# A change to a kernel

A Trainium2 kernel in Tile for eight cores. Each change is traced through the code before it is run; then its result is given, and at the end why.

## The inputs

From the reference program:

~~~python
kernel_name = 'mk_adj_ffn_d1_adj_r2_f2d2fd'
~~~

The reference program's inputs, by name, type and shape, before any split over the cores:

~~~text
x: bfloat16 [10000, 128]
adj: bfloat16 [10000, 10000]
L0_gnn_item_feat: bfloat16 [10000, 128]
L0_gnn_W_item: bfloat16 [128, 128]
L0_gnn_b_item: bfloat16 [128]
L0_gnn_W_user: bfloat16 [128, 128]
L0_gnn_b_user: bfloat16 [128]
L0_ffn_W_ih: bfloat16 [512, 128]
L0_ffn_W_hh: bfloat16 [512, 128]
L0_ffn_b_ih: bfloat16 [512]
L0_ffn_b_hh: bfloat16 [512]
L0_ffn_W_lin: bfloat16 [2, 128]
L0_ffn_b_lin: bfloat16 [2]
L0_ffn_fw_att: bfloat16 [1, 128]
L0_ffn_bw_att: bfloat16 [1, 128]
~~~

## The kernel

This version passes the check below.

~~~python
import numpy as np
import concourse.bass as bass
import concourse.tile as tile
from concourse import mybir
from concourse.expressions_rust import smin
ACT = mybir.ActivationFunctionType
ALU = mybir.AluOpType
BF = mybir.dt.bfloat16
F32 = mybir.dt.float32
U32 = mybir.dt.uint32
L = 20
K = 64
NB = 5
TB = 4
FP = 4
NBLK = 10
STARTS = [min(63 * r, 436) for r in range(8)]
FIRST = [0] + [1] * 6 + [63 * 6 + 64 - 436]
GSC = [0.5, 0.5, 1.0, 0.5]
def input_shard_spec():
    return {}
def _tables():
    ident = np.eye(128, dtype=np.float32)
    cen = ident - 1.0 / 128
    avg = np.full((128, 128), 1.0 / 128, np.float32)
    core = np.zeros((8, 128), np.float32)
    for r in range(8):
        core[r, 0:8] = (np.arange(8) < r)
        core[r, 8:8 + K] = (np.arange(K) >= FIRST[r])
    ind = np.zeros((8, 4 * K), np.float32)
    for j in range(4):
        ind[j, j * K:(j + 1) * K] = GSC[j]
        ind[4 + j, j * K:(j + 1) * K] = GSC[j]
    return np.concatenate([ident, cen, avg], 1), core, ind
def kernel(tc, ins, outs):
    nc = tc.nc
    out = outs[0]
    V, S, G, PE, SY = nc.vector, nc.scalar, nc.gpsimd, nc.tensor, nc.sync
    sqtab, coretab, indtab = _tables()
    t_sq = nc.inline_tensor(sqtab, name="sqtab")
    t_core = nc.inline_tensor(coretab, name="coretab")
    t_ind = nc.inline_tensor(indtab, name="indtab")
    pid = SY.partition_id()
    row0 = SY.snap(smin(pid * 63, 436) * L, min_val=0, max_val=436 * L)
    pidx = SY.snap(pid, min_val=0, max_val=7)
    adjw = ins["adj"][bass.ds(row0, K * L), :]
    from contextlib import ExitStack
    with ExitStack() as es:
        cst = es.enter_context(tc.sbuf_pool(name="cst", bufs=1))
        big = es.enter_context(tc.sbuf_pool(name="big", bufs=1))
        wrk = es.enter_context(tc.sbuf_pool(name="wrk", bufs=2))
        ps_m = es.enter_context(tc.psum_pool(name="ps_m", bufs=2))
        ps_a = es.enter_context(tc.psum_pool(name="ps_a", bufs=1))
        ps_z = es.enter_context(tc.psum_pool(name="ps_z", bufs=2))
        sq = cst.tile([128, 384], F32, name="sq")
        SY.dma_start(out=sq[:], in_=t_sq[:, :])
        wnat = cst.tile([128, 10, 128], BF, name="wnat")
        SY.dma_start(out=wnat[:, 0, :], in_=ins["L0_gnn_W_item"][:, :])
        SY.dma_start(out=wnat[:, 1, :], in_=ins["L0_gnn_W_user"][:, :])
        SY.dma_start(out=wnat[:, 2:6, :], in_=ins["L0_ffn_W_ih"][:, :].rearrange("(j p) d -> p j d", p=128))
        SY.dma_start(out=wnat[:, 6:10, :], in_=ins["L0_ffn_W_hh"][:, :].rearrange("(j p) d -> p j d", p=128))
        bi = cst.tile([1, 128], BF, name="bi")
        SY.dma_start(out=bi[:], in_=ins["L0_gnn_b_item"][:].unsqueeze(0))
        Fr = big.tile([128, 40, 256], BF, name="Fr")
        feat = ins["L0_gnn_item_feat"]
        V.memset(Fr[:, 39, :], 0.0)
        for q in range(4):
            SY.dma_start(out=Fr[32 * q:32 * q + 2, 39, :],
                         in_=feat[2500 * q + 2496:2500 * q + 2500, :].rearrange("(j s) d -> j (s d)", s=2))
        for h in range(3):
            for q in range(4):
                a, b = 13 * h, 13 * h + 13
                SY.dma_start(out=Fr[32 * q:32 * q + 32, a:b, :],
                             in_=feat[2500 * q + 64 * a:2500 * q + 64 * b, :].rearrange("(c j s) d -> j c (s d)", j=32, s=2))
        xr = cst.tile([K, L * 128], BF, name="xr")
        SY.dma_start(out=xr[:], in_=ins["x"][bass.ds(row0, K * L), :].rearrange("(k t) d -> k (t d)", t=L))
        bu8 = cst.tile([128, 1], BF, name="bu8")
        SY.dma_start(out=bu8[:], in_=ins["L0_gnn_b_user"][:].unsqueeze(1))
        brow = cst.tile([8, 128], BF, name="brow")
        SY.dma_start(out=brow[0:4, :], in_=ins["L0_ffn_b_ih"][:].rearrange("(j p) -> j p", j=4))
        SY.dma_start(out=brow[4:8, :], in_=ins["L0_ffn_b_hh"][:].rearrange("(j p) -> j p", j=4))
        ind_f = cst.tile([8, 4 * K], F32, name="ind_f")
        SY.dma_start(out=ind_f[:], in_=t_ind[:, :])
        late = cst.tile([128, 8], BF, name="late")
        SY.dma_start(out=late[:, 0:2], in_=ins["L0_ffn_W_lin"][:, :].rearrange("l h -> h l"))
        SY.dma_start(out=late[:, 2:3], in_=ins["L0_ffn_fw_att"][:, :].rearrange("o h -> h o"))
        SY.dma_start(out=late[:, 3:4], in_=ins["L0_ffn_bw_att"][:, :].rearrange("o h -> h o"))
        SY.dma_start(out=late[:, 4:6], in_=ins["L0_ffn_b_lin"][:].partition_broadcast(128))
        core = cst.tile([128, 128], F32, name="core")
        SY.dma_start(out=core[:], in_=t_core[bass.ds(pidx, 1), :].squeeze(0).partition_broadcast(128))
        idb = cst.tile([128, 128], BF, name="idb")
        cen = cst.tile([128, 128], BF, name="cen")
        avg = cst.tile([128, 128], BF, name="avg")
        V.tensor_copy(idb[:], sq[:, 0:128])
        V.tensor_copy(cen[:], sq[:, 128:256])
        V.tensor_copy(avg[:], sq[:, 256:384])
        idf = sq[:, 0:128]
        ind = cst.tile([8, 4 * K], BF, name="ind")
        V.tensor_copy(ind[:], ind_f[:])
        ones = cst.tile([1, 128], BF, name="ones")
        V.memset(ones[:], 1.0)
        bi4 = cst.tile([1, 512], BF, name="bi4")
        for j in range(4):
            V.tensor_copy(bi4[:, 128 * j:128 * j + 128], bi[:])
        bu = cst.tile([128, 1], F32, name="bu")
        V.tensor_copy(bu[:], bu8[:])
        wT = cst.tile([128, 10, 128], BF, name="wT")
        for j in range(10):
            p = ps_m.tile([128, 128], BF, name="m")
            PE.transpose(p[:], wnat[:, j, :], idb[:])
            sc = 1.0
            if 2 <= j < 6:
                sc = GSC[j - 2]
            if j >= 6:
                sc = GSC[j - 6] * 0.5
            V.tensor_scalar_mul(wT[:, j, :], p[:], sc)
        hS = big.tile([128, 80, 128], BF, name="hS")
        for c4 in range(20):
            p = ps_m.tile([128, 512], BF, name="m")
            for j in range(4):
                bl = c4 * 4 + j
                PE.transpose(p[:, 128 * j:128 * j + 128], Fr[:, bl // 2, 128 * (bl % 2):128 * (bl % 2) + 128], idb[:])
            ft = wrk.tile([128, 512], BF, name="ft", bufs=3)
            V.tensor_copy(ft[:], p[:])
            hp = ps_z.tile([128, 512], F32, name="zA" if c4 % 2 else "zB")
            PE.matmul(hp[:], ones[:], bi4[:], start=True, stop=False)
            for j in range(4):
                PE.matmul(hp[:, 128 * j:128 * j + 128], ft[:, 128 * j:128 * j + 128], wT[:, 0, :], start=False, stop=(j == 3))
            S.copy(hS[:, 4 * c4:4 * c4 + 4, :].rearrange("p a d -> p (a d)"), hp[:])
        N = L * K
        xT = cst.tile([128, N], BF, name="xT")
        for g in range(5):
            p = ps_m.tile([128, 256], BF, name="m")
            for j in range(4):
                t = 4 * g + j
                PE.transpose(p[:, 64 * j:64 * j + 64], xr[:, 128 * t:128 * t + 128], idb[0:64, 0:64])
            V.tensor_copy(xT[:, 256 * g:256 * g + 256], p[:])
        onf = cst.tile([128, 128], F32, name="onf")
        V.memset(onf[:], 1.0)
        I32 = mybir.dt.int32
        def layernorm(dst, src, n):
            m = n // 128
            xc = ps_m.tile([128, n], F32, name="m")
            PE.matmul(xc[:], cen[:], src, start=True, stop=True)
            s2 = wrk.tile([128, n], BF, name="s2")
            S.activation(s2[:], xc[:], ACT.Square)
            va = ps_m.tile([128, m], F32, name="m")
            for i in range(m):
                PE.matmul(va[:, i:i + 1], s2[:, 128 * i:128 * i + 128], avg[:, 0:1], start=True, stop=True)
            nt = wrk.tile([128, 5, m], F32, name="nt")
            v, y, a, c = (nt[:, i, :] for i in range(4))
            V.tensor_scalar(v, va[:], 1e-5, None, ALU.add)
            V.tensor_scalar(y.bitcast(I32), v.bitcast(I32), 1, None, ALU.logical_shift_right)
            V.tensor_scalar(y.bitcast(I32), y.bitcast(I32), -1, 0x5f3759df, ALU.mult, ALU.add)
            for _ in range(2):
                V.tensor_tensor(a, y, y, ALU.mult)
                V.scalar_tensor_tensor(c, v, -0.5, a, ALU.mult, ALU.mult)
                V.scalar_tensor_tensor(y, c, 1.5, y, ALU.add, ALU.mult)
            dg = wrk.tile([128, n], F32, name="dg")
            rs = ps_m.tile([128, n], F32, name="m")
            for i in range(m):
                V.tensor_scalar(dg[:, 128 * i:128 * i + 128], idf, y[:, i:i + 1], None, ALU.mult)
                PE.matmul(rs[:, 128 * i:128 * i + 128], onf[:], dg[:, 128 * i:128 * i + 128], start=True, stop=True)
            rb = wrk.tile([128, n], F32, name="rb")
            S.copy(rb[:], rs[:])
            V.tensor_tensor(dst, xc[:], rb[:], ALU.mult)
        xhu = cst.tile([128, N], BF, name="xhu")
        for g in range(NB):
            layernorm(xhu[:, 256 * g:256 * g + 256], xT[:, 256 * g:256 * g + 256], 256)
        latef = cst.tile([128, 8], F32, name="latef")
        V.tensor_copy(latef[:, 0:6], late[:, 0:6])
        wl = cst.tile([128, 2, 128], BF, name="wl")
        V.memset(wl[:], 1.0)
        V.tensor_scalar(wl[:, 0, :], wl[:, 0, :], latef[:, 0:1], -1.0, ALU.mult, ALU.mult)
        V.tensor_scalar(wl[:, 1, :], wl[:, 1, :], latef[:, 1:2], None, ALU.mult)
        cc_ = cst.tile([128, 8], F32, name="cc_")
        V.tensor_scalar(cc_[:, 0:1], latef[:, 4:5], latef[:, 5:6], 2.0, ALU.subtract, ALU.mult)
        V.tensor_scalar(cc_[:, 1:2], latef[:, 2:3], latef[:, 3:4], 0.5, ALU.subtract, ALU.mult)
        V.tensor_scalar(cc_[:, 2:3], latef[:, 3:4], 0.5, None, ALU.mult)
        V.tensor_scalar(cc_[:, 3:4], latef[:, 2:3], -0.5, None, ALU.mult)
        dfw = cst.tile([128, 128], BF, name="dfw")
        V.tensor_scalar(dfw[:], idf, cc_[:, 3:4], None, ALU.mult)
        dinc = cst.tile([128, 128], F32, name="dinc")
        V.tensor_scalar(dinc[:], idf, cc_[:, 1:2], None, ALU.mult)
        xh = cst.tile([128, N], BF, name="xh")
        hE = cst.tile([128, K + 1], BF, name="hE")
        V.memset(hE[:], 0.0)
        X1p = cst.tile([128, 10, 2, K], BF, name="X1p")
        Hb = cst.tile([128, 10, 2, K], BF, name="Hb")
        W2 = cst.tile([128, 10, 2, K], BF, name="W2")
        In = cst.tile([128, 10, 2, K], F32, name="In")
        def at(tl, t, a=0, b=K):
            return tl[:, t % 10, t // 10, a:b]
        def wide_state(n, nm):
            ts = [cst.tile([128, 4 * n], F32, name=f"g{nm}{i}") for i in range(2)]
            return ts
        G1 = wide_state(K, "p")
        V.memset(G1[0][:, 3 * K:4 * K], 0.0)
        GA = wide_state(32, "a")
        GB = wide_state(32, "b")
        def step(z, n, zo, xcols, hprev, g, gn_c, hout, nm):
            if hprev is not None:
                for j in range(4):
                    PE.matmul(z[:, j * n:(j + 1) * n], wT[:, 6 + j, :], hprev, start=False, stop=(j == 3), skip_group_check=True)
            S.activation(g[:, 0:3 * n], z[:, 0:3 * n], ACT.Tanh)
            to = wrk.tile([128, n], F32, name="to" + nm)
            S.activation(to[:], z[:, 3 * n:4 * n], ACT.Tanh)
            P = wrk.tile([128, 2 * n], F32, name="P" + nm)
            V.scalar_tensor_tensor(P[:], g[:, 0:2 * n], 1.0, g[:, 2 * n:4 * n], ALU.add, ALU.mult)
            V.scalar_tensor_tensor(gn_c, P[:, n:2 * n], 0.5, P[:, 0:n], ALU.mult, ALU.add)
            tcn = wrk.tile([128, n], F32, name="tc" + nm)
            S.activation(tcn[:], gn_c, ACT.Tanh, scale=0.5)
            V.scalar_tensor_tensor(hout, to[:], 1.0, tcn[:], ALU.add, ALU.mult)
        def zpre(z, n, xcols):
            iv = ind[:, :].rearrange("p (j k) -> p j k", j=4)[:, :, 0:n]
            PE.matmul(z[:], brow[:], iv, start=True, stop=False, skip_group_check=True)
            for j in range(4):
                PE.matmul(z[:, j * n:(j + 1) * n], wT[:, 2 + j, :], xcols, start=False, stop=False, skip_group_check=True)
        hp1 = [cst.tile([128, K], BF, name=f"hp1_{i}") for i in range(2)]
        for b in range(NB):
            acc = ps_a.tile([128, 256], F32, name="acc")
            PE.matmul(acc[:], wT[:, 1, :], xhu[:, 256 * b:256 * b + 256], start=True, stop=False)
            for f in range(FP):
                f0, f1 = 640 * f, min(640 * f + 640, 2500)
                raw = big.tile([128, TB, 2, 640], BF, name="rawl" if f == FP - 1 else "raw", bufs=2 if f == FP - 1 else 4)
                if f == FP - 1:
                    G.memset(raw[:, :, :, 580:640], 0.0)
                for q in range(4):
                    for kg in range(2):
                        src = adjw[32 * L * kg:32 * L * (kg + 1), 2500 * q + f0:2500 * q + f1]
                        src = src.rearrange("(k t) f -> k t f", t=L)[:, TB * b:TB * b + TB, :]
                        SY.dma_start(out=raw[32 * q:32 * q + 32, :, kg, 0:f1 - f0], in_=src)
                tr = wrk.tile([128, 8, 640], BF, name="tr", bufs=4)
                for g in range(8):
                    V.transpose(tr[:, g, :].bitcast(U32), raw[:, g // 2, g % 2, :].bitcast(U32))
                for c in range(NBLK):
                    for s in range(2):
                        mv = tr[:, :, 64 * c:64 * c + 64].rearrange("p g (i s) -> p g i s", s=2)[:, :, :, s]
                        PE.matmul(acc[:], hS[:, 2 * (NBLK * f + c) + s, :], mv, start=False,
                                  stop=(f == FP - 1 and c == NBLK - 1 and s == 1))
            cols = slice(256 * b, 256 * b + 256)
            rl = wrk.tile([128, 256], BF, name="rl")
            S.activation(rl[:], acc[:], ACT.Relu, bias=bu[:])
            x1 = wrk.tile([128, 256], BF, name="x1")
            V.tensor_tensor(x1[:], rl[:], xT[:, cols], ALU.add)
            layernorm(xh[:, cols], x1[:], 256)
            for t in range(TB * b, TB * b + TB):
                G.tensor_copy(at(X1p, t), x1[:, K * (t - TB * b):K * (t - TB * b) + K])
            for t in range(TB * b, TB * b + TB):
                z = ps_z.tile([128, 4 * K], F32, name="zA")
                xcols = xh[:, K * t:K * t + K]
                zpre(z, K, xcols)
                hprev = None if t == 0 else hp1[(t + 1) % 2][:]
                g = G1[t % 2]
                if t < L - 1:
                    step(z, K, None, xcols, hprev, g, G1[(t + 1) % 2][:, 3 * K:4 * K], hp1[t % 2][:], "p")
                else:
                    CE = cst.tile([128, K + 1], F32, name="CE")
                    V.memset(CE[:, 0:1], 0.0)
                    step(z, K, None, xcols, hprev, g, CE[:, 1:K + 1], hE[:, 1:K + 1], "p")
        V.tensor_copy(GA[0][:, 96:128], CE[:, 0:32])
        V.tensor_copy(GB[0][:, 96:128], CE[:, 32:64])
        CF = cst.tile([128, K], F32, name="CF")
        for t in range(L):
            for n_, (GX, o) in enumerate(((GA, 0), (GB, 32))):
                nm = "ab"[n_]
                z = ps_z.tile([128, 128], F32, name="zA" if n_ == 0 else "zB")
                xcols = xh[:, K * t + o:K * t + o + 32]
                zpre(z, 32, xcols)
                hprev = hE[:, o:o + 32] if t == 0 else at(Hb, t - 1, o, o + 32)
                gn = GX[(t + 1) % 2][:, 96:128] if t < L - 1 else CF[:, o:o + 32]
                step(z, 32, None, xcols, hprev, GX[t % 2], gn, at(Hb, t, o, o + 32), nm)
            d = ps_a.tile([128, K], F32, name="d")
            PE.matmul(d[:], wl[:, 1, :], at(Hb, t), start=True, stop=False)
            PE.matmul(d[:], wl[:, 0, :], at(Hb, t), start=False, stop=True)
            V.scalar_tensor_tensor(at(W2, t), d[:], cc_[:, 0:1], at(Hb, t), ALU.is_gt, ALU.mult)
            if t == 0:
                G.tensor_copy(at(In, 0), at(W2, 0))
            else:
                G.tensor_tensor(at(In, t), at(In, t - 1), at(W2, t), ALU.add)
        tm = cst.tile([128, K], F32, name="tm")
        V.tensor_tensor(tm[:], at(In, L - 1), core[:, 8:8 + K], ALU.mult)
        sc = cst.tile([128, K], F32, name="sc")
        V.tensor_tensor_scan(sc[:], tm[:], tm[:], 0.0, ALU.add, ALU.bypass)
        pre = cst.tile([128, 2], F32, name="pre")
        V.tensor_copy(pre[:, 0:1], sc[:, K - 1:K])
        V.tensor_copy(pre[:, 1:2], sc[:, K - 1:K])
        every = cst.tile([128, 8, 2], F32, name="every")
        with tc.collective(replica_groups=[list(range(8))], shared_outs=[every[:]], sems=1) as cc:
            (recv,) = cc.sems
            cc.remote_dma_broadcast_einops(every[:], pre[:], remote_sem=recv, repeat="R p f -> S p R f")
            cc.wait_inc(recv, 16, acquire=[every[:]])
        mk = cst.tile([128, 8], F32, name="mk")
        V.tensor_tensor(mk[:], every[:, :, 0], core[:, 0:8], ALU.mult)
        st = cst.tile([128, 4], F32, name="st")
        V.reduce_sum(st[:, 0:1], mk[:], axis=mybir.AxisListType.X)
        V.reduce_sum(st[:, 1:2], every[:, :, 0], axis=mybir.AxisListType.X)
        V.tensor_scalar(st[:, 2:3], st[:, 0:1], cc_[:, 1:2], None, ALU.mult)
        V.scalar_tensor_tensor(st[:, 3:4], st[:, 1:2], cc_[:, 2:3], st[:, 2:3], ALU.mult, ALU.add)
        V.tensor_tensor(sc[:], sc[:], tm[:], ALU.subtract)
        con = cst.tile([128, 2, K], F32, name="con")
        for u in range(2):
            V.tensor_scalar(con[:, u, :], sc[:], cc_[:, 1:2], st[:, 3:4], ALU.mult, ALU.add)
        osb = cst.tile([128, 10, 128], BF, name="osb")
        pr = lambda tl, j: tl[:, j].rearrange("p u k -> p (u k)")
        for j4 in range(0, 10, 4):
            n = min(4, 10 - j4)
            po = ps_m.tile([128, 512], F32, name="m")
            for jj in range(n):
                j = j4 + jj
                o = po[:, 128 * jj:128 * jj + 128]
                PE.matmul(o, pr(X1p, j), idb[:], start=True, stop=False)
                PE.matmul(o, pr(Hb, j), idb[:], start=False, stop=False)
                PE.matmul(o, pr(W2, j), dfw[:], start=False, stop=False)
                PE.matmul(o, pr(In, j), dinc[:], start=False, stop=False)
                PE.matmul(o, con[:].rearrange("p u k -> p (u k)"), idf, start=False, stop=True)
            V.tensor_copy(osb[:, j4:j4 + n, :].rearrange("p a d -> p (a d)"), po[:, 0:128 * n])
        allo = big.tile([128, 8, 1280], BF, name="allo", tag="Fr")
        with tc.collective(replica_groups=[list(range(8))], shared_outs=[allo[:]], sems=1) as cc:
            (recv,) = cc.sems
            cc.remote_dma_broadcast_einops(allo[:], osb[:].rearrange("p a d -> p (a d)"), remote_sem=recv, repeat="R p f -> S p R f")
            cc.wait_inc(recv, 16, acquire=[allo[:]])
        for r in range(8):
            dst = out[STARTS[r] * L:(STARTS[r] + K) * L, :].rearrange("(k u j) d -> u k (j d)", k=K, u=2)
            for u in range(2):
                SY.dma_start(out=dst[u, FIRST[r]:K], in_=allo[64 * u + FIRST[r]:64 * u + 64, r, :])
~~~

## The check

Each version is built for the chip and then run in the instruction-level simulator with its race detector on. The run must end, and the outputs must be finite and agree with the reference within bounds. A version can fail by a data race, a semaphore race, a deadlock, NaN or inf, wrong values, a read of memory that it has not written, or a refusal by the build. The simulator fills memory that was never written with NaN and refuses most reads of bytes that still belong to an earlier tile. Tile gives a tile its slot at its first write; tiles of one tag take their slots in the order in which the code first writes them, while other ready work may be reordered; a deadlock over slots is found when the kernel is built.

## Change 1, to the kernel above

~~~diff
--- before.py
+++ after.py
@@ -10,10 +10,7 @@
 U32 = mybir.dt.uint32
 L = 20
 K = 64
-NB = 5
-TB = 4
-FP = 4
-NBLK = 10
+BATCH = [(4, 4), (4, 4), (4, 4), (4, 4), (2, 4), (1, 2), (1, 2)]
 STARTS = [min(63 * r, 436) for r in range(8)]
 FIRST = [0] + [1] * 6 + [63 * 6 + 64 - 436]
 GSC = [0.5, 0.5, 1.0, 0.5]
@@ -50,63 +47,92 @@
         big = es.enter_context(tc.sbuf_pool(name="big", bufs=1))
         wrk = es.enter_context(tc.sbuf_pool(name="wrk", bufs=2))
         ps_m = es.enter_context(tc.psum_pool(name="ps_m", bufs=2))
-        ps_a = es.enter_context(tc.psum_pool(name="ps_a", bufs=1))
+        ps_a = es.enter_context(tc.psum_pool(name="ps_a", bufs=2))
         ps_z = es.enter_context(tc.psum_pool(name="ps_z", bufs=2))
+        E = mybir.EngineType
+        es.enter_context(tc.manual_schedule(engines={E.PE, E.DVE, E.Activation, E.Pool, E.SP}))
+        N = L * K
+        I32 = mybir.dt.int32
+        feat = ins["L0_gnn_item_feat"]
         sq = cst.tile([128, 384], F32, name="sq")
-        SY.dma_start(out=sq[:], in_=t_sq[:, :])
+        S.dma_start(out=sq[:], in_=t_sq[:, :])
         wnat = cst.tile([128, 10, 128], BF, name="wnat")
-        SY.dma_start(out=wnat[:, 0, :], in_=ins["L0_gnn_W_item"][:, :])
-        SY.dma_start(out=wnat[:, 1, :], in_=ins["L0_gnn_W_user"][:, :])
-        SY.dma_start(out=wnat[:, 2:6, :], in_=ins["L0_ffn_W_ih"][:, :].rearrange("(j p) d -> p j d", p=128))
-        SY.dma_start(out=wnat[:, 6:10, :], in_=ins["L0_ffn_W_hh"][:, :].rearrange("(j p) d -> p j d", p=128))
+        S.dma_start(out=wnat[:, 0, :], in_=ins["L0_gnn_W_item"][:, :])
         bi = cst.tile([1, 128], BF, name="bi")
-        SY.dma_start(out=bi[:], in_=ins["L0_gnn_b_item"][:].unsqueeze(0))
+        S.dma_start(out=bi[:], in_=ins["L0_gnn_b_item"][:].unsqueeze(0))
         Fr = big.tile([128, 40, 256], BF, name="Fr")
-        feat = ins["L0_gnn_item_feat"]
-        V.memset(Fr[:, 39, :], 0.0)
-        for q in range(4):
-            SY.dma_start(out=Fr[32 * q:32 * q + 2, 39, :],
-                         in_=feat[2500 * q + 2496:2500 * q + 2500, :].rearrange("(j s) d -> j (s d)", s=2))
         for h in range(3):
             for q in range(4):
                 a, b = 13 * h, 13 * h + 13
                 SY.dma_start(out=Fr[32 * q:32 * q + 32, a:b, :],
                              in_=feat[2500 * q + 64 * a:2500 * q + 64 * b, :].rearrange("(c j s) d -> j c (s d)", j=32, s=2))
+        G.memset(Fr[:, 39, :], 0.0)
+        for q in range(4):
+            G.dma_start(out=Fr[32 * q:32 * q + 2, 39, :],
+                        in_=feat[2500 * q + 2496:2500 * q + 2500, :].rearrange("(j s) d -> j (s d)", s=2))
+        S.dma_start(out=wnat[:, 1, :], in_=ins["L0_gnn_W_user"][:, :])
+        S.dma_start(out=wnat[:, 2:6, :], in_=ins["L0_ffn_W_ih"][:, :].rearrange("(j p) d -> p j d", p=128))
+        S.dma_start(out=wnat[:, 6:10, :], in_=ins["L0_ffn_W_hh"][:, :].rearrange("(j p) d -> p j d", p=128))
         xr = cst.tile([K, L * 128], BF, name="xr")
         SY.dma_start(out=xr[:], in_=ins["x"][bass.ds(row0, K * L), :].rearrange("(k t) d -> k (t d)", t=L))
         bu8 = cst.tile([128, 1], BF, name="bu8")
-        SY.dma_start(out=bu8[:], in_=ins["L0_gnn_b_user"][:].unsqueeze(1))
+        G.dma_start(out=bu8[:], in_=ins["L0_gnn_b_user"][:].unsqueeze(1))
         brow = cst.tile([8, 128], BF, name="brow")
-        SY.dma_start(out=brow[0:4, :], in_=ins["L0_ffn_b_ih"][:].rearrange("(j p) -> j p", j=4))
-        SY.dma_start(out=brow[4:8, :], in_=ins["L0_ffn_b_hh"][:].rearrange("(j p) -> j p", j=4))
+        G.dma_start(out=brow[0:4, :], in_=ins["L0_ffn_b_ih"][:].rearrange("(j p) -> j p", j=4))
+        G.dma_start(out=brow[4:8, :], in_=ins["L0_ffn_b_hh"][:].rearrange("(j p) -> j p", j=4))
         ind_f = cst.tile([8, 4 * K], F32, name="ind_f")
-        SY.dma_start(out=ind_f[:], in_=t_ind[:, :])
+        G.dma_start(out=ind_f[:], in_=t_ind[:, :])
         late = cst.tile([128, 8], BF, name="late")
-        SY.dma_start(out=late[:, 0:2], in_=ins["L0_ffn_W_lin"][:, :].rearrange("l h -> h l"))
-        SY.dma_start(out=late[:, 2:3], in_=ins["L0_ffn_fw_att"][:, :].rearrange("o h -> h o"))
-        SY.dma_start(out=late[:, 3:4], in_=ins["L0_ffn_bw_att"][:, :].rearrange("o h -> h o"))
-        SY.dma_start(out=late[:, 4:6], in_=ins["L0_ffn_b_lin"][:].partition_broadcast(128))
+        G.dma_start(out=late[:, 0:2], in_=ins["L0_ffn_W_lin"][:, :].rearrange("l h -> h l"))
+        G.dma_start(out=late[:, 2:3], in_=ins["L0_ffn_fw_att"][:, :].rearrange("o h -> h o"))
+        G.dma_start(out=late[:, 3:4], in_=ins["L0_ffn_bw_att"][:, :].rearrange("o h -> h o"))
+        G.dma_start(out=late[:, 4:6], in_=ins["L0_ffn_b_lin"][:].partition_broadcast(128))
         core = cst.tile([128, 128], F32, name="core")
         SY.dma_start(out=core[:], in_=t_core[bass.ds(pidx, 1), :].squeeze(0).partition_broadcast(128))
+        pieces = []
+        t0 = 0
+        for b, (tb, nf) in enumerate(BATCH):
+            nb = 40 // nf
+            for f in range(nf):
+                pieces.append(dict(b=b, t0=t0, tb=tb, f=f, last=f == nf - 1, blk0=f * nb, nb=nb,
+                                   f0=64 * nb * f, f1=min(64 * nb * (f + 1), 2500), w=64 * nb))
+            t0 += tb
+        def load(p):
+            w, tb = p["w"], p["tb"]
+            raw = big.tile([128, 5120], BF, name="rawl" if p["last"] else "raw", bufs=2 if p["last"] else 4)
+            p["raw"] = raw
+            rv = raw[:, 0:tb * 2 * w].rearrange("p (t g f) -> p t g f", t=tb, g=2)
+            n = p["f1"] - p["f0"]
+            if n < w:
+                G.memset(rv[:, :, :, n:w], 0.0)
+            for q in range(4):
+                src = adjw[:, 2500 * q + p["f0"]:2500 * q + p["f1"]].rearrange("(g k t) f -> k t g f", g=2, t=L)
+                SY.dma_start(out=rv[32 * q:32 * q + 32, :, :, 0:n], in_=src[:, p["t0"]:p["t0"] + tb])
+        for p in pieces[:3]:
+            load(p)
         idb = cst.tile([128, 128], BF, name="idb")
         cen = cst.tile([128, 128], BF, name="cen")
         avg = cst.tile([128, 128], BF, name="avg")
-        V.tensor_copy(idb[:], sq[:, 0:128])
-        V.tensor_copy(cen[:], sq[:, 128:256])
-        V.tensor_copy(avg[:], sq[:, 256:384])
-        idf = sq[:, 0:128]
-        ind = cst.tile([8, 4 * K], BF, name="ind")
-        V.tensor_copy(ind[:], ind_f[:])
         ones = cst.tile([1, 128], BF, name="ones")
         V.memset(ones[:], 1.0)
+        onf = cst.tile([128, 128], F32, name="onf")
+        V.memset(onf[:], 1.0)
+        hE = cst.tile([128, K + 1], BF, name="hE")
+        V.memset(hE[:], 0.0)
+        CE = cst.tile([128, K + 1], F32, name="CE")
+        V.memset(CE[:], 0.0)
+        wl = cst.tile([128, 2, 128], BF, name="wl")
+        V.memset(wl[:], 1.0)
+        G1 = [cst.tile([128, 4 * K], F32, name=f"gp{i}") for i in range(2)]
+        V.memset(G1[0][:, 3 * K:4 * K], 0.0)
+        V.tensor_copy(idb[:], sq[:, 0:128])
+        idf = sq[:, 0:128]
         bi4 = cst.tile([1, 512], BF, name="bi4")
         for j in range(4):
             V.tensor_copy(bi4[:, 128 * j:128 * j + 128], bi[:])
-        bu = cst.tile([128, 1], F32, name="bu")
-        V.tensor_copy(bu[:], bu8[:])
         wT = cst.tile([128, 10, 128], BF, name="wT")
-        for j in range(10):
-            p = ps_m.tile([128, 128], BF, name="m")
+        def weight(j):
+            p = ps_a.tile([128, 128], BF, name="acc")
             PE.transpose(p[:], wnat[:, j, :], idb[:])
             sc = 1.0
             if 2 <= j < 6:
@@ -114,7 +140,15 @@
             if j >= 6:
                 sc = GSC[j - 6] * 0.5
             V.tensor_scalar_mul(wT[:, j, :], p[:], sc)
+        weight(0)
         hS = big.tile([128, 80, 128], BF, name="hS")
+        def feat_mm(c4, ft):
+            hp = ps_z.tile([128, 512], F32, name="zA" if c4 % 2 else "zB")
+            PE.matmul(hp[:], ones[:], bi4[:], start=True, stop=False)
+            for j in range(4):
+                PE.matmul(hp[:, 128 * j:128 * j + 128], ft[:, 128 * j:128 * j + 128], wT[:, 0, :], start=False, stop=(j == 3))
+            S.copy(hS[:, 4 * c4:4 * c4 + 4, :].rearrange("p a d -> p (a d)"), hp[:])
+        prev = None
         for c4 in range(20):
             p = ps_m.tile([128, 512], BF, name="m")
             for j in range(4):
@@ -122,40 +156,85 @@
                 PE.transpose(p[:, 128 * j:128 * j + 128], Fr[:, bl // 2, 128 * (bl % 2):128 * (bl % 2) + 128], idb[:])
             ft = wrk.tile([128, 512], BF, name="ft", bufs=3)
             V.tensor_copy(ft[:], p[:])
-            hp = ps_z.tile([128, 512], F32, name="zA" if c4 % 2 else "zB")
-            PE.matmul(hp[:], ones[:], bi4[:], start=True, stop=False)
-            for j in range(4):
-                PE.matmul(hp[:, 128 * j:128 * j + 128], ft[:, 128 * j:128 * j + 128], wT[:, 0, :], start=False, stop=(j == 3))
-            S.copy(hS[:, 4 * c4:4 * c4 + 4, :].rearrange("p a d -> p (a d)"), hp[:])
-        N = L * K
+            if prev is not None:
+                feat_mm(*prev)
+            prev = (c4, ft)
+        feat_mm(*prev)
+        V.tensor_copy(cen[:], sq[:, 128:256])
+        V.tensor_copy(avg[:], sq[:, 256:384])
         xT = cst.tile([128, N], BF, name="xT")
         for g in range(5):
             p = ps_m.tile([128, 256], BF, name="m")
             for j in range(4):
                 t = 4 * g + j
                 PE.transpose(p[:, 64 * j:64 * j + 64], xr[:, 128 * t:128 * t + 128], idb[0:64, 0:64])
-            V.tensor_copy(xT[:, 256 * g:256 * g + 256], p[:])
-        onf = cst.tile([128, 128], F32, name="onf")
-        V.memset(onf[:], 1.0)
-        I32 = mybir.dt.int32
+            S.copy(xT[:, 256 * g:256 * g + 256], p[:])
+        weight(1)
+        def late_consts():
+            ind = cst.tile([8, 4 * K], BF, name="ind")
+            V.tensor_copy(ind[:], ind_f[:])
+            bu = cst.tile([128, 1], F32, name="bu")
+            V.tensor_copy(bu[:], bu8[:])
+            yield ind, bu
+            for j in range(2, 10):
+                weight(j)
+                yield
+            latef = cst.tile([128, 8], F32, name="latef")
+            V.tensor_copy(latef[:, 0:6], late[:, 0:6])
+            yield
+            cc_ = cst.tile([128, 8], F32, name="cc_")
+            V.tensor_scalar(wl[:, 0, :], wl[:, 0, :], latef[:, 0:1], -1.0, ALU.mult, ALU.mult)
+            V.tensor_scalar(wl[:, 1, :], wl[:, 1, :], latef[:, 1:2], None, ALU.mult)
+            V.tensor_scalar(cc_[:, 0:1], latef[:, 4:5], latef[:, 5:6], 2.0, ALU.subtract, ALU.mult)
+            V.tensor_scalar(cc_[:, 1:2], latef[:, 2:3], latef[:, 3:4], 0.5, ALU.subtract, ALU.mult)
+            V.tensor_scalar(cc_[:, 2:3], latef[:, 3:4], 0.5, None, ALU.mult)
+            V.tensor_scalar(cc_[:, 3:4], latef[:, 2:3], -0.5, None, ALU.mult)
+            yield
+            dfw = cst.tile([128, 128], BF, name="dfw")
+            V.tensor_scalar(dfw[:], idf, cc_[:, 3:4], None, ALU.mult)
+            dinc = cst.tile([128, 128], F32, name="dinc")
+            V.tensor_scalar(dinc[:], idf, cc_[:, 1:2], None, ALU.mult)
+            yield cc_, dfw, dinc
+        lc = late_consts()
+        ind, bu = next(lc)
+        def newton(v, y, a, c):
+            V.tensor_scalar(y.bitcast(I32), v.bitcast(I32), 1, None, ALU.logical_shift_right)
+            yield
+            V.tensor_scalar(y.bitcast(I32), y.bitcast(I32), -1, 0x5f3759df, ALU.mult, ALU.add)
+            yield
+            for _ in range(2):
+                V.tensor_tensor(a, y, y, ALU.mult)
+                yield
+                V.scalar_tensor_tensor(c, v, -0.5, a, ALU.mult, ALU.mult)
+                yield
+                V.scalar_tensor_tensor(y, c, 1.5, y, ALU.add, ALU.mult)
+                yield
         def layernorm(dst, src, n):
-            m = n // 128
             xc = ps_m.tile([128, n], F32, name="m")
             PE.matmul(xc[:], cen[:], src, start=True, stop=True)
             s2 = wrk.tile([128, n], BF, name="s2")
             S.activation(s2[:], xc[:], ACT.Square)
+            yield
+            if n <= 64:
+                va = ps_m.tile([128, n], F32, name="m")
+                PE.matmul(va[:], avg[:], s2[:], start=True, stop=True)
+                nt = wrk.tile([128, 4, n], F32, name="ntw")
+                v, y, a, c = (nt[:, i, :] for i in range(4))
+                V.tensor_scalar(v, va[:], 1e-5, None, ALU.add)
+                yield
+                yield from newton(v, y, a, c)
+                V.tensor_tensor(dst, xc[:], y, ALU.mult)
+                yield
+                return
+            m = n // 128
             va = ps_m.tile([128, m], F32, name="m")
             for i in range(m):
                 PE.matmul(va[:, i:i + 1], s2[:, 128 * i:128 * i + 128], avg[:, 0:1], start=True, stop=True)
-            nt = wrk.tile([128, 5, m], F32, name="nt")
+            nt = wrk.tile([128, 4, m], F32, name="nt")
             v, y, a, c = (nt[:, i, :] for i in range(4))
             V.tensor_scalar(v, va[:], 1e-5, None, ALU.add)
-            V.tensor_scalar(y.bitcast(I32), v.bitcast(I32), 1, None, ALU.logical_shift_right)
-            V.tensor_scalar(y.bitcast(I32), y.bitcast(I32), -1, 0x5f3759df, ALU.mult, ALU.add)
-            for _ in range(2):
-                V.tensor_tensor(a, y, y, ALU.mult)
-                V.scalar_tensor_tensor(c, v, -0.5, a, ALU.mult, ALU.mult)
-                V.scalar_tensor_tensor(y, c, 1.5, y, ALU.add, ALU.mult)
+            yield
+            yield from newton(v, y, a, c)
             dg = wrk.tile([128, n], F32, name="dg")
             rs = ps_m.tile([128, n], F32, name="m")
             for i in range(m):
@@ -163,121 +242,182 @@
                 PE.matmul(rs[:, 128 * i:128 * i + 128], onf[:], dg[:, 128 * i:128 * i + 128], start=True, stop=True)
             rb = wrk.tile([128, n], F32, name="rb")
             S.copy(rb[:], rs[:])
+            yield
             V.tensor_tensor(dst, xc[:], rb[:], ALU.mult)
+            yield
         xhu = cst.tile([128, N], BF, name="xhu")
-        for g in range(NB):
-            layernorm(xhu[:, 256 * g:256 * g + 256], xT[:, 256 * g:256 * g + 256], 256)
-        latef = cst.tile([128, 8], F32, name="latef")
-        V.tensor_copy(latef[:, 0:6], late[:, 0:6])
-        wl = cst.tile([128, 2, 128], BF, name="wl")
-        V.memset(wl[:], 1.0)
-        V.tensor_scalar(wl[:, 0, :], wl[:, 0, :], latef[:, 0:1], -1.0, ALU.mult, ALU.mult)
-        V.tensor_scalar(wl[:, 1, :], wl[:, 1, :], latef[:, 1:2], None, ALU.mult)
-        cc_ = cst.tile([128, 8], F32, name="cc_")
-        V.tensor_scalar(cc_[:, 0:1], latef[:, 4:5], latef[:, 5:6], 2.0, ALU.subtract, ALU.mult)
-        V.tensor_scalar(cc_[:, 1:2], latef[:, 2:3], latef[:, 3:4], 0.5, ALU.subtract, ALU.mult)
-        V.tensor_scalar(cc_[:, 2:3], latef[:, 3:4], 0.5, None, ALU.mult)
-        V.tensor_scalar(cc_[:, 3:4], latef[:, 2:3], -0.5, None, ALU.mult)
-        dfw = cst.tile([128, 128], BF, name="dfw")
-        V.tensor_scalar(dfw[:], idf, cc_[:, 3:4], None, ALU.mult)
-        dinc = cst.tile([128, 128], F32, name="dinc")
-        V.tensor_scalar(dinc[:], idf, cc_[:, 1:2], None, ALU.mult)
-        xh = cst.tile([128, N], BF, name="xh")
-        hE = cst.tile([128, K + 1], BF, name="hE")
-        V.memset(hE[:], 0.0)
         X1p = cst.tile([128, 10, 2, K], BF, name="X1p")
         Hb = cst.tile([128, 10, 2, K], BF, name="Hb")
         W2 = cst.tile([128, 10, 2, K], BF, name="W2")
         In = cst.tile([128, 10, 2, K], F32, name="In")
         def at(tl, t, a=0, b=K):
             return tl[:, t % 10, t // 10, a:b]
-        def wide_state(n, nm):
-            ts = [cst.tile([128, 4 * n], F32, name=f"g{nm}{i}") for i in range(2)]
-            return ts
-        G1 = wide_state(K, "p")
-        V.memset(G1[0][:, 3 * K:4 * K], 0.0)
-        GA = wide_state(32, "a")
-        GB = wide_state(32, "b")
-        def step(z, n, zo, xcols, hprev, g, gn_c, hout, nm):
+        xh = cst.tile([128, N], BF, name="xh")
+        GA = [cst.tile([128, 128], F32, name=f"ga{i}") for i in range(2)]
+        GB = [cst.tile([128, 128], F32, name=f"gb{i}") for i in range(2)]
+        hp1 = [cst.tile([128, K], BF, name=f"hp1_{i}") for i in range(2)]
+        def zpre(t, o, n, nm):
+            z = ps_z.tile([128, 4 * n], F32, name=nm)
+            xcols = xh[:, K * t + o:K * t + o + n]
+            iv = ind[:, :].rearrange("p (j k) -> p j k", j=4)[:, :, 0:n]
+            PE.matmul(z[:], brow[:], iv, start=True, stop=False, skip_group_check=True)
+            for j in range(4):
+                PE.matmul(z[:, j * n:(j + 1) * n], wT[:, 2 + j, :], xcols, start=False, stop=False, skip_group_check=True)
+            return z
+        def step(z, n, hprev, g, gn_c, hout, nm):
             if hprev is not None:
                 for j in range(4):
                     PE.matmul(z[:, j * n:(j + 1) * n], wT[:, 6 + j, :], hprev, start=False, stop=(j == 3), skip_group_check=True)
             S.activation(g[:, 0:3 * n], z[:, 0:3 * n], ACT.Tanh)
             to = wrk.tile([128, n], F32, name="to" + nm)
             S.activation(to[:], z[:, 3 * n:4 * n], ACT.Tanh)
+            yield
             P = wrk.tile([128, 2 * n], F32, name="P" + nm)
             V.scalar_tensor_tensor(P[:], g[:, 0:2 * n], 1.0, g[:, 2 * n:4 * n], ALU.add, ALU.mult)
+            yield
             V.scalar_tensor_tensor(gn_c, P[:, n:2 * n], 0.5, P[:, 0:n], ALU.mult, ALU.add)
             tcn = wrk.tile([128, n], F32, name="tc" + nm)
             S.activation(tcn[:], gn_c, ACT.Tanh, scale=0.5)
+            yield
             V.scalar_tensor_tensor(hout, to[:], 1.0, tcn[:], ALU.add, ALU.mult)
-        def zpre(z, n, xcols):
-            iv = ind[:, :].rearrange("p (j k) -> p j k", j=4)[:, :, 0:n]
-            PE.matmul(z[:], brow[:], iv, start=True, stop=False, skip_group_check=True)
-            for j in range(4):
-                PE.matmul(z[:, j * n:(j + 1) * n], wT[:, 2 + j, :], xcols, start=False, stop=False, skip_group_check=True)
-        hp1 = [cst.tile([128, K], BF, name=f"hp1_{i}") for i in range(2)]
-        for b in range(NB):
-            acc = ps_a.tile([128, 256], F32, name="acc")
-            PE.matmul(acc[:], wT[:, 1, :], xhu[:, 256 * b:256 * b + 256], start=True, stop=False)
-            for f in range(FP):
-                f0, f1 = 640 * f, min(640 * f + 640, 2500)
-                raw = big.tile([128, TB, 2, 640], BF, name="rawl" if f == FP - 1 else "raw", bufs=2 if f == FP - 1 else 4)
-                if f == FP - 1:
-                    G.memset(raw[:, :, :, 580:640], 0.0)
-                for q in range(4):
-                    for kg in range(2):
-                        src = adjw[32 * L * kg:32 * L * (kg + 1), 2500 * q + f0:2500 * q + f1]
-                        src = src.rearrange("(k t) f -> k t f", t=L)[:, TB * b:TB * b + TB, :]
-                        SY.dma_start(out=raw[32 * q:32 * q + 32, :, kg, 0:f1 - f0], in_=src)
-                tr = wrk.tile([128, 8, 640], BF, name="tr", bufs=4)
-                for g in range(8):
-                    V.transpose(tr[:, g, :].bitcast(U32), raw[:, g // 2, g % 2, :].bitcast(U32))
-                for c in range(NBLK):
-                    for s in range(2):
-                        mv = tr[:, :, 64 * c:64 * c + 64].rearrange("p g (i s) -> p g i s", s=2)[:, :, :, s]
-                        PE.matmul(acc[:], hS[:, 2 * (NBLK * f + c) + s, :], mv, start=False,
-                                  stop=(f == FP - 1 and c == NBLK - 1 and s == 1))
-            cols = slice(256 * b, 256 * b + 256)
-            rl = wrk.tile([128, 256], BF, name="rl")
-            S.activation(rl[:], acc[:], ACT.Relu, bias=bu[:])
-            x1 = wrk.tile([128, 256], BF, name="x1")
+            yield
+        ready = [0]
+        def pass1():
+            for t in range(L):
+                while ready[0] <= t:
+                    yield
+                z = zpre(t, 0, K, "zA")
+                hprev = None if t == 0 else hp1[(t + 1) % 2][:]
+                cn = G1[(t + 1) % 2][:, 3 * K:4 * K] if t < L - 1 else CE[:, 1:K + 1]
+                ho = hp1[t % 2][:] if t < L - 1 else hE[:, 1:K + 1]
+                yield from step(z, K, hprev, G1[t % 2], cn, ho, "p")
+        accs = {}
+        def finish(b, t0, tb):
+            n = K * tb
+            acc = accs.pop(b)
+            cols = slice(K * t0, K * t0 + n)
+            rl = wrk.tile([128, n], BF, name="rl")
+            S.activation(rl[:], acc[:, 0:n], ACT.Relu, bias=bu[:])
+            yield
+            x1 = wrk.tile([128, n], BF, name="x1")
             V.tensor_tensor(x1[:], rl[:], xT[:, cols], ALU.add)
-            layernorm(xh[:, cols], x1[:], 256)
-            for t in range(TB * b, TB * b + TB):
-                G.tensor_copy(at(X1p, t), x1[:, K * (t - TB * b):K * (t - TB * b) + K])
-            for t in range(TB * b, TB * b + TB):
-                z = ps_z.tile([128, 4 * K], F32, name="zA")
-                xcols = xh[:, K * t:K * t + K]
-                zpre(z, K, xcols)
-                hprev = None if t == 0 else hp1[(t + 1) % 2][:]
-                g = G1[t % 2]
-                if t < L - 1:
-                    step(z, K, None, xcols, hprev, g, G1[(t + 1) % 2][:, 3 * K:4 * K], hp1[t % 2][:], "p")
-                else:
-                    CE = cst.tile([128, K + 1], F32, name="CE")
-                    V.memset(CE[:, 0:1], 0.0)
-                    step(z, K, None, xcols, hprev, g, CE[:, 1:K + 1], hE[:, 1:K + 1], "p")
+            yield
+            for t in range(t0, t0 + tb):
+                G.tensor_copy(at(X1p, t), x1[:, K * (t - t0):K * (t - t0) + K])
+            yield from layernorm(xh[:, cols], x1[:], n)
+            ready[0] = t0 + tb
+        def users():
+            t0 = 0
+            for b, (tb, nf) in enumerate(BATCH):
+                cols = slice(K * t0, K * (t0 + tb))
+                yield from layernorm(xhu[:, cols], xT[:, cols], K * tb)
+                udone.add(b)
+                t0 += tb
+        udone = set()
+        res = {}
+        def consts():
+            for r in lc:
+                if r is not None:
+                    res["c"] = r
+                yield
+        fin = []
+        others = [consts(), users()]
+        lstm = pass1()
+        lstm_done = [False]
+        def adv(gens, all_=False):
+            for g in list(gens) if all_ else gens[:1]:
+                try:
+                    next(g)
+                except StopIteration:
+                    gens.remove(g)
+        def adv_lstm():
+            if not lstm_done[0]:
+                try:
+                    next(lstm)
+                except StopIteration:
+                    lstm_done[0] = True
+        def mms(p):
+            n = 64 * p["tb"]
+            if p["f"] == 0:
+                accs[p["b"]] = ps_a.tile([128, 256], F32, name="acc")
+            acc = accs[p["b"]]
+            tr = p["tr"][:, 0:p["tb"] * 2 * p["w"]].rearrange("p (g f) -> p g f", f=p["w"])
+            for c in range(p["nb"]):
+                for s in range(2):
+                    mv = tr[:, :, 64 * c:64 * c + 64].rearrange("p g (i s) -> p g i s", s=2)[:, :, :, s]
+                    PE.matmul(acc[:, 0:n], hS[:, 2 * (p["blk0"] + c) + s, :], mv, start=(p["f"] == 0 and c == 0 and s == 0), stop=False)
+                    yield
+            if p["last"]:
+                while p["b"] not in udone:
+                    adv(others, True)
+                cols = slice(K * p["t0"], K * p["t0"] + n)
+                PE.matmul(acc[:, 0:n], wT[:, 1, :], xhu[:, cols], start=False, stop=True)
+                fin.append(finish(p["b"], p["t0"], p["tb"]))
+        pend = None
+        for i, p in enumerate(pieces):
+            if i + 3 < len(pieces):
+                load(pieces[i + 3])
+            tot = p["tb"] * 2 * p["w"] // 2
+            p["tr"] = wrk.tile([128, 5120], BF, name="tr", bufs=3)
+            unit = 640 if i < 6 else 320
+            nu = tot // unit
+            nm = 2 * pieces[i - 1]["nb"] if i else 0
+            for u in range(nu):
+                V.transpose(p["tr"][:, 2 * unit * u:2 * unit * (u + 1)].bitcast(U32),
+                            p["raw"][:, 2 * unit * u:2 * unit * (u + 1)].bitcast(U32))
+                if pend is not None:
+                    for _ in range(-(-nm // nu)):
+                        next(pend, None)
+                adv(fin)
+                adv(others, True)
+                adv_lstm()
+            if pend is not None:
+                for _ in pend:
+                    pass
+            pend = mms(p)
+        for _ in pend:
+            pass
+        while not lstm_done[0] or fin or others:
+            adv(fin)
+            adv(others, True)
+            adv_lstm()
+        cc_, dfw, dinc = res["c"]
         V.tensor_copy(GA[0][:, 96:128], CE[:, 0:32])
         V.tensor_copy(GB[0][:, 96:128], CE[:, 32:64])
         CF = cst.tile([128, K], F32, name="CF")
-        for t in range(L):
-            for n_, (GX, o) in enumerate(((GA, 0), (GB, 32))):
-                nm = "ab"[n_]
-                z = ps_z.tile([128, 128], F32, name="zA" if n_ == 0 else "zB")
-                xcols = xh[:, K * t + o:K * t + o + 32]
-                zpre(z, 32, xcols)
-                hprev = hE[:, o:o + 32] if t == 0 else at(Hb, t - 1, o, o + 32)
-                gn = GX[(t + 1) % 2][:, 96:128] if t < L - 1 else CF[:, o:o + 32]
-                step(z, 32, None, xcols, hprev, GX[t % 2], gn, at(Hb, t, o, o + 32), nm)
-            d = ps_a.tile([128, K], F32, name="d")
+        def gate(t):
+            d = ps_a.tile([128, K], F32, name="acc")
             PE.matmul(d[:], wl[:, 1, :], at(Hb, t), start=True, stop=False)
             PE.matmul(d[:], wl[:, 0, :], at(Hb, t), start=False, stop=True)
+            return d
+        def gated(t, d):
             V.scalar_tensor_tensor(at(W2, t), d[:], cc_[:, 0:1], at(Hb, t), ALU.is_gt, ALU.mult)
             if t == 0:
                 G.tensor_copy(at(In, 0), at(W2, 0))
             else:
                 G.tensor_tensor(at(In, t), at(In, t - 1), at(W2, t), ALU.add)
+        zs = [zpre(0, 0, 32, "zA"), zpre(0, 32, 32, "zB")]
+        d = None
+        for t in range(L):
+            sts = []
+            for i, (GX, o) in enumerate(((GA, 0), (GB, 32))):
+                hprev = hE[:, o:o + 32] if t == 0 else at(Hb, t - 1, o, o + 32)
+                gn = GX[(t + 1) % 2][:, 96:128] if t < L - 1 else CF[:, o:o + 32]
+                sts.append(step(zs[i], 32, hprev, GX[t % 2], gn, at(Hb, t, o, o + 32), "ab"[i]))
+            for s_ in sts:
+                next(s_)
+            if t:
+                d = gate(t - 1)
+            if t < L - 1:
+                zs = [zpre(t + 1, 0, 32, "zA"), zpre(t + 1, 32, 32, "zB")]
+            for s_ in sts:
+                next(s_)
+                next(s_)
+            if t:
+                gated(t - 1, d)
+            for s_ in sts:
+                next(s_)
+        gated(L - 1, gate(L - 1))
         tm = cst.tile([128, K], F32, name="tm")
         V.tensor_tensor(tm[:], at(In, L - 1), core[:, 8:8 + K], ALU.mult)
         sc = cst.tile([128, K], F32, name="sc")
~~~

### Trace

1. Hunks in order.
 - Constants: `NB/TB/FP/NBLK` are replaced by `BATCH`, seven batches of (time steps, pieces).
 - Pools: `ps_a` goes to `bufs=2`, and `manual_schedule` covers PE, DVE, Activation, Pool and SP.
 - Loads: several DMAs move to the S and G queues. `Fr[:, 39, :]` is zeroed by G. `load(p)` writes a flat `raw` of 5120 elements, tags `raw`(4) and `rawl`(2).
 - Constants: memsets move earlier. `weight(j)` now uses `ps_a` tag `acc`.
 - Feature loop: `feat_mm` runs one trip behind the transposes. `late_consts` becomes a generator.
 - `layernorm` and `newton` become generators; `layernorm` still takes `xc`, `va` and `rs` from `ps_m` tag `m`, and n <= 64 takes a short form.
 - `pass1`, `finish`, `users` and `mms` are generators stepped from the piece loop. `tr` has `bufs=3`.
 - Pass 2: `gate` uses tag `acc`, and `zpre` is issued one step ahead.

2. PSUM space. `ps_m` has tag `m` × 2, `ps_a` has `acc` × 2, and `ps_z` has `zA` and `zB` × 2 each: 2 + 2 + 4 = 8 banks. The Trainium skill gives 8 banks of 2 KiB per partition. The widest tiles are 512 F32, 2 KiB each. The sum fits exactly, since the old separate tag `d` is gone.

3. Loads. Is `Fr[:, 39, :]` zeroed before its tail rows arrive? `G.memset` precedes the `G.dma_start` in text and Tile tracks the overlapping write. Rows 0..38 come from the three DMAs with `a:b` = 0:13, 13:26, 26:39. All 40 are written.
 For pieces with a short tail, f = 3 gives f0 = 1920, f1 = 2500, n = 580 and w = 640; the memset covers 580:640. For batches 5 and 6, nb = 20, w = 1280, f = 1 gives n = 1220, and the memset covers 1220:1280. `raw` is complete for every column transposed.

4. Slots of `raw`, `rawl` and `tr`. Before the loop pieces 0, 1 and 2 take three `raw` slots. Trip 0 loads piece 3 (`rawl`), trip 1 loads piece 4 (`raw`, the fourth), and trip 2 loads piece 5, needing the slot of piece 0, whose transposes were issued on trip 0. At trip 20, piece 23 takes `rawl` with 21 live and 19 finished. Each reuse waits on earlier work. `tr` needs pieces i and i−1 only, against 3 slots.

5. New transposes. For i < 6, `unit` = 640 U32 and tot = 4·2·640/2 = 2560, so nu = 4. A unit's 1280 BF16 is two groups of 640, both multiples of 32 U32, so the flat 32-column blocks stay in their groups. For i >= 6 the unit is 320. The view in `mms` with f = `p["w"]` matches this layout. Four full batches, one of 2 and two of 1 give 20 steps and 24 pieces.

6. `acc`. `mms` starts with `start=(... f == 0 and c == 0 and s == 0)` and adds the W_user term last with `stop=True`. While it is open, `weight(2..9)` uses the other slot: the transpose is followed by its DVE copy in the same step. `consts()` finishes these early, one per unit, while only acc of batch 0 is open. No blockage there.

7. `ps_m`, the shared tag. `users()` and `finish()` both run `layernorm`, interleaved by `adv(fin)` and `adv(others, True)`. Within one call, `xc` is held from its matmul until `V.tensor_tensor(dst, xc[:], rb[:], ALU.mult)`, while `va` and then `rs` each need another slot. One call peaks at two of the two slots. Question: are two calls ever inside `xc` together?

8. Count the yields of a wide `layernorm`: 1 after the Square, 2 after `v`, 3 to 10 in `newton` (2 + 2×3), 11 after `S.copy(rb[:], rs[:])`, 12 after the final multiply. `users` therefore spends nexts 1 to 12 on batch 0; next 13 adds 0 to `udone` and reaches yield 1 of batch 1.

9. Where does `finish(0)` appear? Pieces 0 to 3 belong to batch 0. `mms(piece 3)` becomes `pend` at the end of trip 3. On trip 4, nm = 20 and nu = 4, so five nexts a unit give exactly its 20 yields. The tail with `fin.append(...)` runs in `for _ in pend` after trip 4's units. By then 5 trips × 4 units = 20 nexts have gone to `users`: batch 1 is at yield 8, inside `newton`, with its `xc` in a slot and its `va` finished. `while p["b"] not in udone` does not loop, since 0 is present.

10. Trip 5, unit by unit, fin first:
 - u0: `finish` writes `rl`; `users` next 21, yield 9.
 - u1: `finish` writes `x1`; `users` next 22, yield 10, newton done.
 - u2: `finish` issues the X1p copies and enters `layernorm`: `xc` is written by `PE.matmul(xc[:], cen[:], src, ...)`, taking the second slot. Then `users` next 23 issues `dg` and `rs = ps_m.tile([128, n], F32, name="m")` with its first matmul.
 At that matmul both slots hold live `xc` tiles.

11. Can either slot free up? The `xc` of `users` batch 1 is last read by the multiply with `rb`, and `rb` is copied from `rs`, the tile that is waiting. The `xc` of `finish(0)` is last read by its own final multiply, which needs its own `va` and `rs`: these are tiles of tag `m` first written after the blocked `rs`, in the code's order. Its own chain needs PE matmuls behind the blocked one under `manual_schedule`. So `rs` waits for `xc` A, which waits for `rs`; and for `xc` B, which waits for PE work behind `rs`. This is a closed cycle.

12. Could reordering or other readers break it? The engines are listed in `manual_schedule`, and even without that the first writes of one tag keep code order. `xT` and the feature transposes, the other users of tag `m`, are all issued before the loop. No line frees or copies `xc` early. The old code called `layernorm` whole, each finishing before the next in text, so it never held two.

13. Remaining places. `CE` and `hE` are memset whole before `pass1`. `ready[0]` gates `zpre` until `xh` is issued. Pass 2 fills W2 and In for t − 1 one step late, then `gated(L - 1, ...)` completes t = 19. In `gate`, `at(Hb, t - 1)` was written in the previous trip. The VectorE multiply in the short `layernorm` has only `xc` from PSUM and `y` from SBUF, within the one-PSUM-input rule the Trainium skill states. No earlier failure shows.

14. Weighing. The slot cycle on tag `m` follows from fixed Python counts, so it lies on every schedule, and the build comes before any data is run. The forecast is a deadlock over PSUM slots, at the third unit of piece 5, where `users` of batch 1 asks for `rs` while `finish(0)` holds the other `xc`.

Verdict before the run: it deadlocks (chance of passing: 4 in 100).

### Result

The version deadlocked.

~~~text
concourse.bass_interp.DeadlockException: Deadlock detected!
Tile m_785 (needed by I-787, InstMatmult from kernel.py::242) is waiting for a slot of tag 'm' (without tag= or offset=, a tile's tag is its name) of pool 'ps_m' (bufs=2); all of that tag's slots are held by m_680, m_780.
Tile raw_1049 (needed by I-1050, InstDMACopy from kernel.py::110) is waiting for a slot of tag 'raw' (without tag= or offset=, a tile's tag is its name) of pool 'big' (bufs=4); all of that tag's slots are held by raw_668, raw_745, raw_804, raw_861.
If the tiles on a line above must be live at the same time, raise bufs= for their tag or give some of them another tag.
Core 0, ins I-789, InstMatmult from kernel.py::242 deadlocked waiting for instruction I-787, InstMatmult from kernel.py::242 to start in instruction I-789
Core 0, ins I-791, InstTensorCopy from kernel.py::244 deadlocked waiting for instruction I-787, InstMatmult from kernel.py::242 to complete in instruction I-791
Core 0, ins I-791, InstTensorCopy from kernel.py::244 deadlocked waiting for instruction I-789, InstMatmult from kernel.py::242 to complete in instruction I-791
Core 0, ins I-793, InstMatmult from kernel.py::348 deadlocked waiting for instruction I-789, InstMatmult from kernel.py::242 to start in instruction I-793
Core 0, ins I-794, InstMatmult from kernel.py::348 deadlocked waiting for instruction I-793, InstMatmult from kernel.py::348 to start in instruction I-794
Core 0, ins I-795, InstMatmult from kernel.py::348 deadlocked waiting for instruction I-794, InstMatmult from kernel.py::348 to start in instruction I-795
Core 0, ins I-799, InstMatmult from kernel.py::232 deadlocked waiting for instruction I-787, InstMatmult from kernel.py::242 to start in instruction I-799
Core 0, ins I-799, InstMatmult from kernel.py::232 deadlocked waiting for instruction I-797, InstMatmult from concourse/kernel
~~~

## Trying a fix

Steps 10 and 11 found it: waiting `m_785` is the `rs` of `users()` at line 242, and holders `m_680` and `m_780` are the two `xc` tiles. The printed `raw_1049` wait follows. Idle tag `zB` can serve `users()`, leaving `m` to `finish()`.

~~~diff
--- before.py
+++ after.py
@@ -210,6 +210,6 @@
                 V.scalar_tensor_tensor(y, c, 1.5, y, ALU.add, ALU.mult)
                 yield
-        def layernorm(dst, src, n):
-            xc = ps_m.tile([128, n], F32, name="m")
+        def layernorm(dst, src, n, ps, tg):
+            xc = ps.tile([128, n], F32, name=tg)
             PE.matmul(xc[:], cen[:], src, start=True, stop=True)
             s2 = wrk.tile([128, n], BF, name="s2")
@@ -217,5 +217,5 @@
             yield
             if n <= 64:
-                va = ps_m.tile([128, n], F32, name="m")
+                va = ps.tile([128, n], F32, name=tg)
                 PE.matmul(va[:], avg[:], s2[:], start=True, stop=True)
                 nt = wrk.tile([128, 4, n], F32, name="ntw")
@@ -228,5 +228,5 @@
                 return
             m = n // 128
-            va = ps_m.tile([128, m], F32, name="m")
+            va = ps.tile([128, m], F32, name=tg)
             for i in range(m):
                 PE.matmul(va[:, i:i + 1], s2[:, 128 * i:128 * i + 128], avg[:, 0:1], start=True, stop=True)
@@ -237,5 +237,5 @@
             yield from newton(v, y, a, c)
             dg = wrk.tile([128, n], F32, name="dg")
-            rs = ps_m.tile([128, n], F32, name="m")
+            rs = ps.tile([128, n], F32, name=tg)
             for i in range(m):
                 V.tensor_scalar(dg[:, 128 * i:128 * i + 128], idf, y[:, i:i + 1], None, ALU.mult)
@@ -305,5 +305,5 @@
             for t in range(t0, t0 + tb):
                 G.tensor_copy(at(X1p, t), x1[:, K * (t - t0):K * (t - t0) + K])
-            yield from layernorm(xh[:, cols], x1[:], n)
+            yield from layernorm(xh[:, cols], x1[:], n, ps_m, "m")
             ready[0] = t0 + tb
         def users():
@@ -311,5 +311,5 @@
             for b, (tb, nf) in enumerate(BATCH):
                 cols = slice(K * t0, K * (t0 + tb))
-                yield from layernorm(xhu[:, cols], xT[:, cols], K * tb)
+                yield from layernorm(xhu[:, cols], xT[:, cols], K * tb, ps_z, "zB")
                 udone.add(b)
                 t0 += tb
~~~

Each tag now serves one `layernorm` at a time, which needs two slots: `adv(fin)` steps only the first `finish`, and `users()` is sequential. `zB` is otherwise written only by the feature loop before and by pass 2 after the drain. PSUM stays at eight banks. The two-slot `nt`, `s2`, `dg` and `rb` tags still suffice. The remaining risk is a later fault, such as the collectives under `manual_schedule`. Chance of passing: 84 in 100.

The patched version was refused by the build.

~~~text
ValueError: Unable to balance aps with more than 3 dims for APs raw_159 and adj with shapes [32, 8, 1, 640] and [32, 4, 2, 640]; aps [[5120, 32], [640, 8], [1, 1], [1, 640]] and [[200000, 32], [10000, 4], [6400000, 2], [1, 640]]
Generated at kernel.py:110
ant_traceback:   File "test.py", line 546, in test_kernel
_ret = kernel(tc, ins, outs)
File "kernel.py", line 112, in kernel
load(p)
File "kernel.py", line 110, in load
SY.dma_start(out=rv[32 * q:32 * q + 32, :, :, 0:n], in_=src[:, p["t0"]:p["t0"] + tb])
I-160:  SP DMACopy wait:S[DMAHW4_88]>=32 out=[sym_ap(raw_159), R64[SP_bcreg0_lo:SP_bcreg0_hi]] in=[sym_ap(adj), R64[SP_bcreg0_lo:SP_bcreg0_hi]] queue=qSPDynamicHW mode=Copy oob_is_err=True cce_op=AluOpType.bypass single_packet=False ant_dge_precooked=False  update:S[DMAHW4_88]+=16 layer=timed_kernel
~~~

### A second try, on top of the first

The slot cycle is no longer reported. The build now refuses a load that the first patch did not touch, so the deadlock most likely hid it. At line 110, called from line 112, `src` groups rows as `k t g f` and one DMA moves it for both `g`. Its pattern is `[[200000, 32], [10000, 4], [6400000, 2], [1, 640]]`: the 10000 step over four `t` and the 6400000 step over two `g` do not merge, and `f` has another step, so four dims remain. The `raw_159` side merges to one step of 640 over 8. The limit is three. The change set this off by dropping the `kg` loop. A repair can issue one DMA per group, each `[32, tb, n]` on both sides. As all pieces use `load`, this one place mends every batch.

~~~diff
--- before.py
+++ after.py
@@ -107,6 +107,8 @@
                 G.memset(rv[:, :, :, n:w], 0.0)
             for q in range(4):
-                src = adjw[:, 2500 * q + p["f0"]:2500 * q + p["f1"]].rearrange("(g k t) f -> k t g f", g=2, t=L)
-                SY.dma_start(out=rv[32 * q:32 * q + 32, :, :, 0:n], in_=src[:, p["t0"]:p["t0"] + tb])
+                for kg in range(2):
+                    src = adjw[32 * L * kg:32 * L * (kg + 1), 2500 * q + p["f0"]:2500 * q + p["f1"]]
+                    src = src.rearrange("(k t) f -> k t f", t=L)[:, p["t0"]:p["t0"] + tb, :]
+                    SY.dma_start(out=rv[32 * q:32 * q + 32, :, kg, 0:n], in_=src)
         for p in pieces[:3]:
             load(p)
~~~

Every load becomes `[32, tb, n]` with three dims on each side, the form the passing kernel used; with `tb` = 1 it is smaller still. The two groups together write the same bytes as before, so `raw` stays complete, and no slot or byte is added. Eight DMAs per piece stand where four stood. What remains is whatever these two faults hid, in the moved DMAs, pass 2 or the collectives. Chance of passing: 85 in 100.

The patched version passed the check.

The pass confirms the separate slots for `users()` and the loads per `kg` in the simulator; the patched version was not run on a chip. It cures both faults. The interleaving of `users()` and `finish()` stays. Given up is the merged load: eight DMAs per piece stand where four stood. For `tb` = 1 that is more than needed, since the `t` dim vanishes and three dims remain. No other place needs mending.

## Why change 1 failed

Slots of a tag go out in the order of first writes, by the stated check, so the build deadlocks when every slot of a tag is held by a tile whose last use waits for the tile that is asked for, or for one first written after it. Before the change each `layernorm` was issued whole: its `rs` was first written before the `xc` of the next call.

The second rule comes from the refusal: a DMA whose two sides still need more than three dims after merging cannot be balanced. The old `kg` loop kept each side at three.

On a chip. The build stops while the instructions are being ordered, so no program exists and nothing reaches a chip.

The trace in hindsight. The forecast was right, by the real cause. Steps 8 to 11 decided it, and their counts hold.

Three side statements are false. Step 12: "the other users of tag `m`, are all issued before the loop"; `po` also uses it, after the loop. Step 6: "while only acc of batch 0 is open"; `weight(2)` to `weight(5)` are issued in trip 0, before any batch's `acc` is written. Step 12 on the old code: "so it never held two"; once `S.copy(rb[:], rs[:])` frees `rs`, the next call's `xc` may be written before the multiply frees the first, which is harmless because the first then waits for no later tile of the tag.

The first result settles step 12's doubt about reordering. Step 3 checked which bytes the loads fill but not the dims of each DMA, and the first try showed that this was a fault as well, so step 13's "No earlier failure shows" left one further fault unseen. The patched version passed, which covers the remaining places of step 13 in the simulator.

To carry over. When a helper that holds one pool tile while asking for another of the same tag is turned into an interleaved generator, count the tiles live across yields over all calls that can be open together, add the one that a call still has to ask for, and compare the sum with `bufs`. A larger sum is a deadlock where no holder can be released without the tile asked for or a later one of the tag. When DMAs are merged, count the dims left on both sides as well.
